# A change to a kernel

A Trainium2 kernel in raw Bass. Each change is traced through the code before it is run; then its result is given, and at the end why.

## The inputs

From the reference program:

~~~python
kernel_name = 'mk_adaln_ffn_d1_seqx_r4_0e0580'
~~~

The reference program's inputs, by name, type and shape:

~~~text
x: float32 [128, 64, 512]
cond_1024: float32 [128, 256]
L0_cond_W3: float32 [256, 512]
L0_cond_b3: float32 [512]
L0_cond_W2: float32 [512, 512]
L0_cond_b2: float32 [512]
L0_ffn_gate_w: float32 [64, 512]
L0_ffn_w_gate: float32 [64, 512, 352]
L0_ffn_w_up: float32 [64, 512, 352]
L0_ffn_w_down: float32 [64, 352, 512]
L0_ffn_sw_gate: float32 [512, 704]
L0_ffn_sw_up: float32 [512, 704]
L0_ffn_sw_down: float32 [704, 512]
~~~

## The kernel

This version passes the check below. Parts that the changes do not touch are left out, as marked.

~~~python
import concourse.bass as bass
from concourse import mybir
from contextlib import ExitStack
F32 = mybir.dt.float32
F32R = mybir.dt.float32r
I32 = mybir.dt.int32
ALU = mybir.AluOpType
ACT = mybir.ActivationFunctionType
AX = mybir.AxisListType.X
P = 128
TOPK = 6
CAP = 64
EXP_UNDERFLOW = -87.3365447
TAKEN = 5.0
SENTINEL = 1.0
def adaln_moe_ffn_kernel(nc, x, cond, W3, b3, W2, b2, gate_w, w_gate, w_up, w_down,
                         sw_gate, sw_up, sw_down, out):
    B, N, D = x.shape
    T = B * N
    Q = cond.shape[1]
    E, _, I = w_gate.shape
    IS = sw_gate.shape[1]
    CH = 512
    NCH = T // CH
    J = CH // P
    KC = D // P
    QC = Q // P
    BPT = P // N
    BPC = CH // N
    NT = IS // P
    TAIL = IS - NT * P
    KT = NT + 1
    GT = 2 * NT + 1
    ROW = D + E
    IT = -(-I // P)
    ITAIL = I - (IT - 1) * P
    NP = E // 2
    NR = CAP // 8
    ND = NCH // 2
    PPC = NP // ND
# ... lines 41 to 43 left out
    table = nc.dram_tensor("table", [T + CAP, ROW], F32, kind="Internal").ap()
    hT = nc.dram_tensor("hT", [ND, P, KC * CH], F32, kind="Internal").ap()
    def chunk_of(v):
        return 2 * v + 1 if v < ND else 2 * (v - ND)
    ctx = ExitStack()
    with ctx:
        arena_bytes = 207 * 1024 + 512
        ctx.enter_context(nc.sbuf_tensor("arena", [P, arena_bytes // 4], F32))
        base = nc.sbuf_base - arena_bytes
        class Place:
            def __init__(self, at):
                self.at = at
            def __call__(self, name, shape, dt=F32):
                n = 4
                for s in shape[1:]:
                    n *= s
                t = nc.alloc_sbuf_tensor_at(name, shape, dt, offset=self.at)
                self.at += -(-n // 32) * 32
                assert self.at <= base + arena_bytes, (name, self.at - base)
                return t
        def sem(name):
            return ctx.enter_context(nc.semaphore(name))
# ... lines 66 to 115 left out
        both = keep("both", [E, 2 * CAP])
# ... lines 117 to 148 left out
        gws = cs("gws", [E, D])
        zrows = hrow[0:CAP, :, :].rearrange("p j d -> p (j d)")
        bank = [ctx.enter_context(nc.psum_tensor(f"bank{i}", [P, 512], F32)) for i in range(8)]
# ... lines 152 to 154 left out
            gate_loaded = sem("gate_loaded")
# ... lines 156 to 166 left out
            stage_split_l = sem("stage_split_l")
# ... lines 168 to 195 left out
            silu_ready = sem("silu_ready")
            prod_ready = sem("prod_ready")
            ah_ready = sem("ah_ready")
            al_ready = sem("al_ready")
# ... lines 200 to 226 left out
        def wait(eng, semaphore, value):
            if value > 0:
                eng.wait_ge(semaphore, value)
# ... lines 230 to 233 left out
        def stage_view(n, k, w):
            return stage[n % 3][:, 0:k * w].rearrange("p (k w) -> p k w", k=k)
# ... lines 236 to 253 left out
        SPLITS = splits_before[len(pieces)]
        assert (GT + J) % 3 == 0
        def xm_tile(t, j):
            return t[:, :, j * P:(j + 1) * P]
        def xm_place(n, j):
            return (prod if n % 2 == 1 and j >= 2 else xm)[:, j % 2, :]
        def logits_bank(n):
            return bank[3] if n % 2 == 0 else bank[6]
        def sums_after(p):
            return 2 * (p + 1) + 2 * min((p + 1) // PPC, ND - 1)
        def down_place(v, j):
            return outst2[:, j % 2, :] if v >= ND and j >= 2 else outst[:, j % 2, :]
        MERGE_STEPS = 1 + 2 * NR
        ROUTE_STEPS = 6
        LAST = NCH - 1
        block = ctx.enter_context(nc.Block())
        @block.sync
        def _(sp):
            def load_x(n):
                if n >= 2:
                    sp.wait_ge(s.xt_filled, J * (n - 1))
                sp.dma_start(x32[:, n % 2, :, :],
                             xf[n * CH:(n + 1) * CH, :].rearrange("(j p) d -> p j d", p=P)).then_inc(x_loaded[n % 2], 16)
            def keep_x(n):
                sp.dma_start(of[n * CH:(n + 1) * CH, :].rearrange("(p r) d -> p (r d)", p=P),
                             xf[n * CH:(n + 1) * CH, :].rearrange("(p r) d -> p (r d)", p=P)).then_inc(s.x_kept, 16)
            def store_hT(u):
                sp.wait_ge(s.cond_taken, KC * (2 * u + 1))
                sp.dma_start(hT[u], h32[:, :, :].rearrange("p k t -> p (k t)")).then_inc(s.hT_stored, 16)
            def load_hT(u):
                sp.wait_ge(s.hT_stored, 16 * (u + 1))
                if u == 0:
                    sp.wait_ge(s.rows_filled, KC * NCH)
                sp.wait_ge(s.hh_ready, KC * (NCH + u))
                sp.wait_ge(s.hl_ready, KC * (NCH + u))
                sp.dma_start(h32[:, :, :].rearrange("p k t -> p (k t)"), hT[u]).then_inc(s.h_loaded, 16)
            def store_rows(n):
                sp.wait_ge(s.rows_taken, KC * (n + 1))
                sp.dma_start(table[n * CH:(n + 1) * CH, 0:D].rearrange("(j p) r -> p j r", p=P),
                             hrow[:, :, :]).then_inc(s.rows_stored, 16)
            def store_scores(n):
                sp.wait_ge(s.scores_ready, n + 1)
                sp.dma_start(table[n * CH:(n + 1) * CH, D:ROW].rearrange("(j p) r -> p j r", p=P),
                             sc[:, n % 2, :, :]).then_inc(scores_stored[n % 2], 16)
            def load_xr(v, j):
                wait(sp, out_stored[j % 2], 16 * (2 * v + j // 2))
                if v == 0 and j < 2:
                    sp.wait_ge(s.stage_split_l, SPLITS)
                at = chunk_of(v) * CH + j * P
                sp.dma_start(outst[:, j % 2, :], xf[at:at + P, :]).then_inc(xr_loaded[j % 2], 16)
            def store_out(v, j):
                sp.wait_ge(s.down_taken, J * v + j + 1)
                at = chunk_of(v) * CH + j * P
                sp.dma_start(of[at:at + P, :], outst[:, j % 2, :]).then_inc(out_stored[j % 2], 16)
            gv = w_gate.rearrange("e (p kc) n -> e p (kc n)", kc=KC)
            uv = w_up.rearrange("e (p kc) n -> e p (kc n)", kc=KC)
            def load_gate(p):
                wait(sp, s.egate_filled, p - 1)
                for e in range(2):
                    sp.dma_start(wg[p % 2][e][:, :], gv[p + NP * e]).then_inc(gate_in[p % 2][e], 16)
            def load_up(p):
                wait(sp, s.eup_filled, p - 1)
                for e in range(2):
                    sp.dma_start(wu[p % 2][e][:, :], uv[p + NP * e]).then_inc(up_in[p % 2][e], 16)
            def load_down(p):
                wait(sp, s.edown_filled, p)
                for e in range(2):
                    src = w_down[p + NP * e]
                    sp.dma_start(wd[e][:, 0:IT - 1, :],
                                 src[0:(IT - 1) * P, :].rearrange("(i p) d -> p i d", p=P)).then_inc(down_in[e], 16)
                    sp.dma_start(wd[e][0:ITAIL, IT - 1, :], src[(IT - 1) * P:I, :]).then_inc(down_in[e], 16)
            sp.dma_start(conds[:, :], cond).then_inc(s.cond_loaded, 16)
            sp.dma_start(w3s[:, :, :], W3.rearrange("(k p) o -> p k o", p=P)).then_inc(s.cond_loaded, 16)
            load_x(0)
            with nc.allow_non_contiguous_dma(reason="two vectors of 512 elements, once"):
                sp.dma_start(b3c[:, :], b3.rearrange("(k p) -> p k", p=P)).then_inc(s.bias_loaded, 16)
                sp.dma_start(b2c[:, :], b2.rearrange("(k p) -> p k", p=P)).then_inc(s.bias_loaded, 16)
            def load_piece(n):
                if n >= 3:
                    sp.wait_ge(s.stage_split_l, splits_before[n - 2])
                for src, dst in pieces[n][0]:
                    sp.dma_start(dst, src).then_inc(stage_loaded[n % 3], 16)
            load_piece(0)
            load_x(1)
            sp.dma_start(gws[:, :], gate_w).then_inc(s.gate_loaded, 16)
            load_piece(1)
            load_piece(2)
            sp.wait_ge(s.zero_rows, 1)
            sp.dma_start(table[T:T + CAP, :], zrows[:, 0:ROW]).then_inc(s.pads_stored, 16)
            sp.dma_start(of[T:T + CAP, :], zrows[:, 0:D]).then_inc(s.pads_stored, 16)
            load_piece(3)
            load_piece(4)
            load_piece(5)
            store_hT(0)
            store_rows(0)
            load_piece(6)
            keep_x(0)
            def body(i):
                a, b, c, d = 2 * i, 2 * i + 1, 2 * i + 2, 2 * i + 3
                if c < NCH:
                    load_x(c)
                if i > 0:
                    store_out(i - 1, 2)
                    load_xr(i - 1, 3)
                store_scores(a)
                store_rows(b)
                if i > 0:
                    store_out(i - 1, 3)
                if c < NCH:
                    load_x(d)
                load_xr(i, 0)
                load_xr(i, 1)
                store_scores(b)
                if c < NCH:
                    store_hT(c // 2)
                    store_rows(c)
                    store_out(i, 0)
                    load_xr(i, 2)
                    store_out(i, 1)
                    keep_x(c)
            for i in range(ND - 1):
                body(i)
            body(ND - 1)
            load_hT(0)
            sp.wait_ge(s.cond_filled, KC * NCH)
            load_gate(0)
            load_up(0)
            sp.wait_ge(s.logits_filled, NCH)
            load_gate(1)
            load_up(1)
            sp.wait_ge(s.rows_stored, 16 * NCH)
            for n in range(2):
                sp.wait_ge(scores_stored[n], 16 * ND)
# ... lines 387 to 408 left out
        def _(pool):
# ... lines 410 to 417 left out
            for n, (_, parts) in enumerate(pieces):
                for k, (h_part, l_part, src) in enumerate(parts):
                    pool.wait_ge(s.stage_split_h, splits_before[n] + k + 1)
                    nc.gpsimd.tensor_tensor(l_part, src, h_part.bitcast(F32),
                                            ALU.subtract).then_inc(s.stage_split_l, 1)
            def gather(p):
                wait(pool, s.y_ready, p - 2)
                nc.gpsimd.indirect_dma_start(
                    out=hg[p % 3][:, :], out_offset=None, in_=table,
                    in_offset=bass.IndirectOffsetOnAxis(ap=idx_pair[:, p:p + 1], axis=0)).then_inc(gathered[p % 3], 16)
            def after_sums(count):
                wait(pool, s.added, 16 * count)
            def scatter(p):
                for e, idx in ((0, idx_pair[0:CAP, p:p + 1]), (1, idx_hi[:, p:p + 1])):
                    pool.wait_ge(s.y_ready, p + 1)
                    after_sums(sums_after(p) - 2 + e)
                    nc.gpsimd.indirect_dma_start(
                        out=of, out_offset=bass.IndirectOffsetOnAxis(ap=idx, axis=0),
                        in_=ysc[p % 3][e * CAP:(e + 1) * CAP, :], in_offset=None,
                        compute_op=ALU.add).then_inc(s.added, 16)
            def add_out(v, half):
                pool.wait_ge(s.down_taken, J * v + 2 * half + 2)
                after_sums(sums_after(PPC * (v - ND) + PPC - 2 if v < 2 * ND - 1 else NP - 1))
                at = chunk_of(v) * CH + 2 * half * P
                nc.gpsimd.dma_start(of[at:at + 2 * P, :].rearrange("(j p) d -> p j d", p=P),
                                    (outst2 if half else outst)[:, :, :],
                                    accum_op=ALU.add).then_inc(s.added, 16)
            pool.wait_ge(s.slots_ready, 1)
            pool.wait_ge(s.rows_stored, 16 * NCH)
            for n in range(2):
                pool.wait_ge(scores_stored[n], 16 * ND)
            pool.wait_ge(s.pads_stored, 32)
            pool.wait_ge(s.xt_filled, J * NCH)
            for p in range(3):
                gather(p)
# ... lines 453 to 465 left out
        def _(act):
            def copy(o, i):
                return nc.scalar.activation(o, i, ACT.Copy)
            def split_xm(n, j):
                if j == 0:
                    wait(act, s.cond_filled, KC * n)
                act.wait_ge(s.xm_ready, J * n + j + 1)
                copy(xm_tile(xmh, j), xm_place(n, j).rearrange("p (k t) -> p k t", k=KC)).then_inc(s.xmh_ready, 1)
            def take_cond(n, oc):
                act.wait_ge(s.cond_filled, KC * n + oc + 1)
                wait(act, s.rows_filled, KC * (n - 1) + oc + 1)
                wait(act, s.hl_ready, KC * (n - 1) + oc + 1)
                if oc == 0:
                    wait(act, s.lraw_filled, n)
                    wait(act, s.gu_filled, GT * (n // 2))
                    wait(act, s.hT_stored, 16 * ((n + 1) // 2))
                nc.scalar.activation(h32[:, oc, :], bank[5 + oc % 2][:, :], ACT.Relu,
                                     bias=b2c[:, oc:oc + 1]).then_inc(s.cond_taken, 1)
                act.wait_ge(s.cond_taken, KC * n + oc + 1)
                copy(hh[:, oc, :], h32[:, oc, :]).then_inc(s.hh_ready, 1)
            def take_rows(n, oc):
                if oc == 0:
                    wait(act, s.rows_stored, 16 * n)
                act.wait_ge(s.rows_filled, KC * n + oc + 1)
                copy(hrow[:, :, oc * P:(oc + 1) * P],
                     bank[7][:, :].rearrange("p (j f) -> p j f", j=J)).then_inc(s.rows_taken, 1)
            def take_lraw(n):
                act.wait_ge(s.lraw_filled, n + 1)
                wait(act, s.logits_filled, n)
                copy(lsb[:, :], bank[5][:, :]).then_inc(s.lraw_taken, 1)
            def exp_scores(n):
                act.wait_ge(s.z_ready, n + 1)
                wait(act, s.scores_ready, n)
                nc.scalar.activation(ez[:, :, :], z[:, :, :], ACT.Exp).then_inc(s.exp_ready, 1)
            def silu(v, i):
                t = min(2 * i, GT - 1)
                act.wait_ge(s.gu_filled, GT * v + t + 1)
                wait(act, s.al_ready, KT * v + i - 1)
                m = TAIL if i == NT else P
                nc.scalar.activation(prod[0:m, i % 2, :], bank[t % 3][0:m, :], ACT.Silu).then_inc(s.silu_ready, 1)
            def split_a(v, i):
                if i == 0:
                    wait(act, s.down_filled, J * v)
                    if v == 0:
                        act.wait_ge(s.stage_split_l, SPLITS)
                act.wait_ge(s.prod_ready, KT * v + i + 1)
                m = TAIL if i == NT else P
                copy(ah[0:m, i, :], prod[0:m, i % 2, :]).then_inc(s.ah_ready, 1)
            def split_piece(n):
                act.wait_ge(stage_loaded[n % 3], 16 * loads_before[n])
                for h_part, _, src in pieces[n][1]:
                    copy(h_part, src).then_inc(s.stage_split_h, 1)
# ... lines 518 to 523 left out
                                          bias=b3c[:, fc:fc + 1])
            op.then_inc(s.q_ready, 1)
            split_piece(0)
            for j in range(J):
                split_xm(0, j)
            act.wait_ge(s.gateT_filled, 1)
            copy(gw2[:, :, 0:E], bank[7][:, 0:KC * E].rearrange("p (k e) -> p k e", k=KC)).then_inc(s.gw2_ready, 1)
            split_piece(1)
            act.wait_ge(s.pads_stored, 32)
            take_cond(0, 0)
            split_piece(2)
            take_cond(0, 1)
            take_rows(0, 0)
            take_cond(0, 2)
            take_rows(0, 1)
            split_piece(3)
            take_cond(0, 3)
            split_xm(1, 0)
            take_rows(0, 2)
            split_xm(1, 1)
            take_rows(0, 3)
            split_xm(1, 2)
            take_lraw(0)
            split_xm(1, 3)
            split_piece(4)
            def body(i):
                a, b, c, d = 2 * i, 2 * i + 1, 2 * i + 2, 2 * i + 3
                v, more = i, 2 * i + 2 < NCH
                take_cond(b, 0)
                exp_scores(a)
                take_cond(b, 1)
                take_rows(b, 0)
                take_cond(b, 2)
                take_rows(b, 1)
                if i == 0:
                    split_piece(5)
                take_cond(b, 3)
                take_rows(b, 2)
                if i == 0:
                    split_piece(6)
                take_rows(b, 3)
                take_lraw(b)
                if more:
                    split_xm(c, 0)
                silu(v, 0)
                if more:
                    split_xm(c, 1)
                split_a(v, 0)
                silu(v, 1)
                if more:
                    split_xm(c, 2)
                else:
                    exp_scores(b)
                split_a(v, 1)
                if more:
                    split_xm(c, 3)
                silu(v, 2)
                split_a(v, 2)
                silu(v, 3)
                split_a(v, 3)
                silu(v, 4)
                split_a(v, 4)
                silu(v, 5)
                split_a(v, 5)
                if more:
                    exp_scores(b)
                    take_cond(c, 0)
                    take_cond(c, 1)
                    take_rows(c, 0)
                    take_cond(c, 2)
                    take_rows(c, 1)
                    take_cond(c, 3)
                    split_xm(d, 0)
                    split_xm(d, 1)
                    take_rows(c, 2)
                    split_xm(d, 2)
                    take_rows(c, 3)
                    split_xm(d, 3)
                    take_lraw(c)
            for i in range(ND):
                body(i)
            def split_h(u):
                act.wait_ge(s.h_loaded, 16 * (u + 1))
                act.wait_ge(s.gu_filled, GT * (ND + u))
                for k in range(KC):
                    copy(hh[:, k, :], h32[:, k, :]).then_inc(s.hh_ready, 1)
            def take_rowsT(p):
                if p < NP:
                    act.wait_ge(s.rowsT_filled, p + 1)
                    copy(hgt[:, :, :], bank[5][:, :].rearrange("p (k t) -> p k t", k=KC)).then_inc(s.rowsT_ready, 1)
            def silu_expert(p):
                act.wait_ge(s.egate_filled, p + 1)
                wait(act, s.eact_ready, p)
                nc.scalar.activation(esilu[:, :], bank[3][:, 0:I], ACT.Silu).then_inc(s.esilu_ready, 1)
            def unit(u):
                v, p = ND + u, PPC * u
                silu(v, 0)
                if u == 0:
                    take_rowsT(0)
                split_a(v, 0)
                silu(v, 1)
                silu_expert(p)
                split_a(v, 1)
                silu(v, 2)
                take_rowsT(p + 1)
                split_a(v, 2)
                silu(v, 3)
                silu_expert(p + 1)
                split_a(v, 3)
                silu(v, 4)
                take_rowsT(p + 2)
                split_a(v, 4)
                silu(v, 5)
                split_a(v, 5)
                silu_expert(p + 2)
                take_rowsT(p + 3)
                split_h(u + 1)
                silu_expert(p + 3)
                take_rowsT(p + 4)
            def last_unit():
                v, p = 2 * ND - 1, NP - PPC
                silu(v, 0)
                split_a(v, 0)
                silu_expert(p)
                silu(v, 1)
                take_rowsT(p + 1)
                split_a(v, 1)
                silu_expert(p + 1)
                silu(v, 2)
                take_rowsT(p + 2)
                split_a(v, 2)
                silu(v, 3)
                silu_expert(p + 2)
                split_a(v, 3)
                take_rowsT(p + 3)
                silu(v, 4)
                silu_expert(p + 3)
                split_a(v, 4)
                silu(v, 5)
                split_a(v, 5)
            split_h(0)
            for u in range(ND - 1):
                unit(u)
            last_unit()
        @block.vector
        def _(dve):
            def lower(o, full, high):
                return nc.vector.tensor_tensor(o, full, high.bitcast(F32), ALU.subtract)
            def take_xt(n, j):
                def xt(q):
                    return bank[3 + q][:, :].rearrange("p (k b t) -> p k b t", k=KC, b=BPT)
                def xm4(q):
                    return xm_place(n, j + q).rearrange("p (k b t) -> p k b t", k=KC, b=BPT)
                def of_batches(t, q):
                    at = n * BPC + (j + q) * BPT
                    return t[:, :, at:at + BPT]
                def spread(t):
                    return t.unsqueeze(3).to_broadcast([P, KC, BPT, N])
                steps = 3 * (J * n + j)
                wait(dve, s.xm_ready, J * n + j)
                for q in range(2):
                    dve.wait_ge(s.xt_filled, J * n + j + q + 1)
                    nc.vector.reduce_sum(vsum[:, q, :, :], xt(q), AX).then_inc(s.vsum_step, 1)
                if n == 0 and j == 0:
                    dve.wait_ge(s.q_ready, 1)
                    nc.vector.tensor_scalar(qnT[:, :, :], qT[:, :, :], float(N), None, ALU.mult).then_inc(s.presets, 1)
                    dve.wait_ge(s.presets, 4)
                for q in range(2):
# ... lines 692 to 698 left out
                    else:
                        wait(dve, s.al_ready, KT * (n // 2))
                    nc.vector.tensor_tensor(xm4(q), xt(q), spread(of_batches(qnT, q)),
                                            ALU.mult).then_inc(s.vsum_step, 1)
                for q in range(2):
                    dve.wait_ge(s.vsum_step, steps + 4 + 2 * q)
                    nc.vector.tensor_tensor(xm4(q), xm4(q), spread(vsum[:, 2 + q, :, :]),
                                            ALU.add).then_inc(s.xm_ready, 1)
            def split_xm(n, j):
                dve.wait_ge(s.xmh_ready, J * n + j + 1)
                lower(xm_tile(xml, j), xm_place(n, j).rearrange("p (k t) -> p k t", k=KC),
                      xm_tile(xmh, j)).then_inc(s.xml_ready, 1)
            def split_h(n, oc):
                dve.wait_ge(s.hh_ready, KC * n + oc + 1)
                lower(hl[:, oc, :], h32[:, oc, :], hh[:, oc, :]).then_inc(s.hl_ready, 1)
            def product(v, i):
                t = min(2 * i + 1, GT - 1)
                dve.wait_ge(s.gu_filled, GT * v + t + 1)
                dve.wait_ge(s.silu_ready, KT * v + i + 1)
                m, up0 = (TAIL, TAIL) if i == NT else (P, 0)
                nc.vector.tensor_tensor(prod[0:m, i % 2, :], bank[t % 3][up0:up0 + m, :], prod[0:m, i % 2, :],
                                        ALU.mult).then_inc(s.prod_ready, 1)
            def split_a(v, i):
                dve.wait_ge(s.ah_ready, KT * v + i + 1)
                if i < NT:
                    lower(al[:, i, :], prod[:, i % 2, :], ah[:, i, :]).then_inc(s.al_ready, 1)
                else:
                    lower(ah[TAIL:P, NT, :], prod[0:TAIL, i % 2, :], ah[0:TAIL, NT, :]).then_inc(s.al_ready, 1)
            def take_down(v, j):
                dve.wait_ge(s.down_filled, J * v + j + 1)
                if v < ND:
                    dve.wait_ge(xr_loaded[j % 2], 16 * (2 * v + j // 2 + 1))
                    nc.vector.tensor_tensor(outst[:, j % 2, :], bank[(GT + j) % 3][:, :], outst[:, j % 2, :],
                                            ALU.add).then_inc(s.down_taken, 1)
                else:
                    u = v - ND
                    if u > 0:
                        dve.wait_ge(s.added, 16 * (sums_after(PPC * (u - 1) + PPC - 2) + 2))
                    elif j < 2:
                        dve.wait_ge(out_stored[j % 2], 32 * ND)
                    nc.vector.tensor_copy(down_place(v, j), bank[(GT + j) % 3][:, :]).then_inc(s.down_taken, 1)
            step = [0]
            def link(op):
                step[0] += 1
                op.then_inc(s.route_step, 1)
                dve.wait_ge(s.route_step, step[0])
# ... lines 745 to 765 left out
            def score(n):
                dve.wait_ge(s.exp_ready, n + 1)
                link(nc.vector.reduce_sum(ssum[:, :], ez[:, :, :], AX))
                link(nc.vector.reciprocal(rsum[:, :], ssum[:, :]))
                wait(dve, scores_stored[n % 2], 16 * (n // 2))
                nc.vector.tensor_tensor(sc[:, n % 2, :, :], ez[:, :, :],
                                        rsum[:, :].unsqueeze(2).to_broadcast([P, J, E]),
                                        ALU.mult).then_inc(s.scores_ready, 1)
            def take_ranksT(i):
                dve.wait_ge(s.ranksT_filled, i + 1)
                wait(dve, s.merge_step, MERGE_STEPS * i)
                nc.vector.tensor_copy(cand[:, CAP:CAP + CH], bank[7][:, :]).then_inc(s.merge_step, 1)
            def merge(i, r):
                eight = first[:, 8 * r:8 * r + 8]
                dve.wait_ge(s.merge_step, MERGE_STEPS * i + 1 + 2 * r)
                nc.vector.max(eight, cand[:, :]).then_inc(s.merge_step, 1)
                dve.wait_ge(s.merge_step, MERGE_STEPS * i + 2 + 2 * r)
                if r < NR - 1:
                    nc.vector.match_replace(cand[:, :], eight, cand[:, :], 0.0).then_inc(s.merge_step, 1)
                else:
                    nc.vector.tensor_copy(cand[:, 0:CAP], first[:, :]).then_inc(s.merge_step, 1)
            def merges(i, rounds):
                for r in rounds:
                    merge(i, r)
            def body(i):
                a, b, c, d = 2 * i, 2 * i + 1, 2 * i + 2, 2 * i + 3
                v, more = i, 2 * i + 2 < NCH
                route(a)
                split_h(b, 0)
                split_h(b, 1)
                score(a)
                split_h(b, 2)
                if i > 0:
                    merge(i - 1, 5)
                split_h(b, 3)
                if i > 0:
                    merge(i - 1, 6)
                    take_down(v - 1, 3)
                    merge(i - 1, 7)
                if not more:
                    last_half(i)
                    return
                take_xt(c, 0)
                route(b)
                split_xm(c, 0)
                product(v, 0)
                split_xm(c, 1)
                split_a(v, 0)
                take_xt(c, 2)
                product(v, 1)
                split_xm(c, 2)
                split_a(v, 1)
                split_xm(c, 3)
                product(v, 2)
                take_ranksT(i)
                split_a(v, 2)
                merge(i, 0)
                merge(i, 1)
                product(v, 3)
                merge(i, 2)
                split_a(v, 3)
                merge(i, 3)
                product(v, 4)
                merge(i, 4)
                split_a(v, 4)
                product(v, 5)
                take_xt(d, 0)
                split_a(v, 5)
                score(b)
                split_h(c, 0)
                split_h(c, 1)
                take_xt(d, 2)
                split_h(c, 2)
                split_h(c, 3)
                split_xm(d, 0)
                split_xm(d, 1)
                split_xm(d, 2)
                split_xm(d, 3)
                take_down(v, 0)
                take_down(v, 1)
                take_down(v, 2)
            def last_half(i):
                b, v = 2 * i + 1, i
                route(b)
                product(v, 0)
                split_a(v, 0)
                score(b)
                take_ranksT(i)
                product(v, 1)
                merge(i, 0)
                split_a(v, 1)
                merge(i, 1)
                merge(i, 2)
                product(v, 2)
                merge(i, 3)
                split_a(v, 2)
                merge(i, 4)
                merge(i, 5)
                product(v, 3)
                merge(i, 6)
                split_a(v, 3)
                merge(i, 7)
                product(v, 4)
                split_a(v, 4)
                product(v, 5)
                split_a(v, 5)
                combine()
                take_down(v, 0)
                slot_ranks()
                take_down(v, 1)
                for k in range(KC):
                    split_h(NCH, k)
                take_down(v, 2)
                slot_rows()
                take_down(v, 3)
            def combine():
                done = [0]
                def then(op):
                    done[0] += 1
                    op.then_inc(s.final_step, 1)
                    dve.wait_ge(s.final_step, done[0])
                dve.wait_ge(s.merge_step, MERGE_STEPS * ND)
                nc.vector.tensor_copy(both[:, 0:CAP], first[0:E, :])
                then(nc.vector.tensor_copy(both[:, CAP:2 * CAP], first[E:P, :]))
                for r in range(NR):
                    eight = final[:, 8 * r:8 * r + 8]
                    then(nc.vector.max(eight, both[:, :]))
                    if r < NR - 1:
                        then(nc.vector.match_replace(both[:, :], eight, both[:, :], 0.0))
            def slot_ranks():
                done = [0]
                def then(op):
                    done[0] += 1
                    op.then_inc(s.rank_step, 1)
                    dve.wait_ge(s.rank_step, done[0])
                for half in range(2):
                    op = nc.vector.tensor_copy(firstp[:, half * CAP:(half + 1) * CAP], final[half * NP:(half + 1) * NP, :])
                then(op)
                then(nc.vector.scalar_tensor_tensor(out=slotp[:, :], in0=firstp[:, :], scalar=0.0, in1=slot_no[:, :],
                                                    op0=ALU.is_equal, op1=ALU.mult))
                nc.vector.tensor_tensor(slotp[:, :], slotp[:, :], firstp[:, :], ALU.subtract).then_inc(s.rank_step, 1)
            def slot_rows():
                dve.wait_ge(s.slots_filled, 1)
                nc.vector.tensor_scalar(idx_pair[:, :], bank[5][:, 0:NP], float(T), None, ALU.add)
                nc.vector.tensor_scalar(idx_hi[:, :], bank[5][0:CAP, NP:2 * NP], float(T), None,
                                        ALU.add).then_inc(s.slots_ready, 1)
# ... lines 912 to 939 left out
            def product_expert(p):
                dve.wait_ge(s.esilu_ready, p + 1)
                dve.wait_ge(s.eup_filled, p + 1)
                wait(dve, s.eactT_filled, p)
                nc.vector.tensor_tensor(eact[:, :], bank[4][:, 0:I], esilu[:, :], ALU.mult).then_inc(s.eact_ready, 1)
            def take_eactT(p):
                dve.wait_ge(s.eactT_filled, p + 1)
                wait(dve, s.edown_filled, p)
                nc.vector.tensor_copy(eactT[:, 0:IT - 1, :],
                                      bank[7][:, 0:(IT - 1) * P].rearrange("p (i t) -> p i t", t=P))
                nc.vector.tensor_copy(eactT[0:ITAIL, IT - 1, :],
                                      bank[7][0:ITAIL, (IT - 1) * P:IT * P]).then_inc(s.eactT_ready, 1)
            def scale_y(p):
                if p < 0:
                    return
                dve.wait_ge(s.edown_filled, p + 1)
                if p >= 3:
                    dve.wait_ge(s.added, 16 * sums_after(p - 3))
                for e in range(2):
                    rows = slice(e * CAP, (e + 1) * CAP)
                    at = D + e * NP + p
                    op = nc.vector.tensor_scalar(ysc[p % 3][rows, :], bank[6][rows, :],
                                                 hg[p % 3][rows, at:at + 1], None, ALU.mult)
                op.then_inc(s.y_ready, 1)
            def unit(u):
                v, p = ND + u, PPC * u
                product(v, 0)
                split_a(v, 0)
                scale_y(p - 1)
                product_expert(p)
                product(v, 1)
                split_a(v, 1)
                take_eactT(p)
                product(v, 2)
                split_a(v, 2)
                scale_y(p)
                product_expert(p + 1)
                product(v, 3)
                split_a(v, 3)
                take_eactT(p + 1)
                product(v, 4)
                product(v, 5)
                split_a(v, 4)
                split_a(v, 5)
                scale_y(p + 1)
                product_expert(p + 2)
                take_down(v, 0)
                take_eactT(p + 2)
                for k in range(KC):
                    split_h(NCH + u + 1, k)
                take_down(v, 1)
                take_down(v, 2)
                scale_y(p + 2)
                product_expert(p + 3)
                take_down(v, 3)
                take_eactT(p + 3)
            def last_unit():
                v, p = 2 * ND - 1, NP - PPC
                product(v, 0)
                split_a(v, 0)
                scale_y(p - 1)
                product_expert(p)
                take_eactT(p)
                product(v, 1)
                split_a(v, 1)
                scale_y(p)
                product_expert(p + 1)
                take_eactT(p + 1)
                product(v, 2)
                split_a(v, 2)
                scale_y(p + 1)
                product_expert(p + 2)
                product(v, 3)
                take_eactT(p + 2)
                split_a(v, 3)
                scale_y(p + 2)
                product_expert(p + 3)
                product(v, 4)
                take_eactT(p + 3)
                split_a(v, 4)
                product(v, 5)
                split_a(v, 5)
                scale_y(p + 3)
                for j in range(J):
                    take_down(v, j)
            for u in range(ND - 1):
                unit(u)
            last_unit()
        @block.tensor
        def _(pe):
            def three(o, st_h, st_l, mv_h, mv_l, first_mm, last_mm):
                nc.tensor.matmul(o, st_h, mv_h, start=first_mm, stop=False)
                nc.tensor.matmul(o, st_h, mv_l, start=False, stop=False)
                return nc.tensor.matmul(o, st_l, mv_h, start=False, stop=last_mm)
            def transpose_x(n, j):
                if j == 0:
                    pe.wait_ge(x_loaded[n % 2], 16 * (n // 2 + 1))
                    wait(pe, s.z_ready, n - 1)
                wait(pe, s.vsum_step, 3 * (J * n + j - 2 - j % 2) + 4 + 2 * (j % 2))
                for k in range(KC):
                    op = nc.tensor.transpose(bank[3 + j % 2][:, k * P:(k + 1) * P],
                                             x32[:, n % 2, j, k * P:(k + 1) * P], ident[:, :])
                op.then_inc(s.xt_filled, 1)
# ... lines 1043 to 1055 left out
            def rows_tile(n, oc):
                pe.wait_ge(s.cond_taken, KC * n + oc + 1)
                wait(pe, s.rows_taken, KC * n + oc)
                if oc == 0 and n >= 2:
                    pe.wait_ge(s.merge_step, MERGE_STEPS * (n // 2 - 1) + 1)
                for j in range(J):
                    op = nc.tensor.transpose(bank[7][:, j * P:(j + 1) * P], h32[:, oc, j * P:(j + 1) * P], ident[:, :])
                op.then_inc(s.rows_filled, 1)
# ... lines 1064 to 1076 left out
            def logits(n):
                pe.wait_ge(s.lraw_taken, n + 1)
                if n % 2 == 0:
                    pe.wait_ge(s.xm_ready, J * (n + 2) - 1)
                else:
                    pe.wait_ge(s.cond_taken, KC * (n + 1))
                for j in range(J):
                    op = nc.tensor.matmul(logits_bank(n)[:, j * E:(j + 1) * E], lsb[:, j * P:(j + 1) * P], fold[:, :],
                                          start=True, stop=True)
                op.then_inc(s.logits_filled, 1)
            def gu_tile(v, t):
                if t == 0:
                    h = KC * (2 * v + 2) if v < ND else KC * (NCH + v - ND + 1)
                    pe.wait_ge(s.hh_ready, h)
                    pe.wait_ge(s.hl_ready, h)
                if t < 3:
                    wait(pe, s.down_taken, J * (v - 1) + t + 2 if v > 0 else 0)
                else:
                    u = t - 3
                    if u % 2 == 0:
                        pe.wait_ge(s.silu_ready, KT * v + u // 2 + 1)
                    else:
                        pe.wait_ge(s.prod_ready, KT * v + u // 2 + 1)
                for k in range(KC):
                    op = three(bank[t % 3][:, :], gu[:, t, 0, k, :], gu[:, t, 1, k, :], hh[:, k, :], hl[:, k, :],
                               k == 0, k == KC - 1)
                op.then_inc(s.gu_filled, 1)
            def ranksT(i):
                pe.wait_ge(s.ranks_ready, 2 * i + 2)
                pe.wait_ge(s.rows_taken, KC * (2 * i + 2))
                for half in range(2):
                    for jj in range(J // 2):
                        c = (half * (J // 2) + jj) * P
                        op = nc.tensor.transpose(
                            bank[7][:, c:c + P],
                            ranks[:, half, 2 * jj:2 * jj + 2, :].rearrange("p j e -> p (j e)"), ident[:, :])
                op.then_inc(s.ranksT_filled, 1)
            def down_tile(v, j):
                if j == 0:
                    pe.wait_ge(s.ah_ready, KT * (v + 1))
                    pe.wait_ge(s.al_ready, KT * (v + 1))
                    if v == 0:
                        pe.wait_ge(s.stage_split_l, SPLITS)
                if j == 3:
                    pe.wait_ge(s.down_taken, J * v + 1)
                o = bank[(GT + j) % 3][:, :]
                t = slice(j * P, (j + 1) * P)
                for k in range(NT):
                    three(o, ah[:, k, t], al[:, k, t], sdh[:, k, :], sdl[:, k, :], k == 0, False)
                nc.tensor.matmul(o, ah[:, NT, t], sdh[:, NT, :], start=False, stop=False)
                op = nc.tensor.matmul(o, ah[:, NT, t], sdl[:, NT, :], start=False, stop=True)
                op.then_inc(s.down_filled, 1)
            pe.wait_ge(s.consts_ident, 2)
            pe.wait_ge(s.cond_loaded, 32)
            for k in range(QC):
                op = nc.tensor.transpose(bank[5][:, k * B:(k + 1) * B], conds[:, k * P:(k + 1) * P], ident[:, :])
            op.then_inc(s.condT_filled, 1)
            pe.wait_ge(s.condT_ready, 1)
            for fc in range(KC):
                for k in range(QC):
                    op = nc.tensor.matmul(bank[6][:, fc * B:(fc + 1) * B], w3s[:, k, fc * P:(fc + 1) * P],
                                          condT[:, k, :], start=(k == 0), stop=(k == QC - 1))
            op.then_inc(s.q_filled, 1)
            transpose_x(0, 0)
            transpose_x(0, 1)
            pe.wait_ge(s.gate_loaded, 16)
            for k in range(KC):
                op = nc.tensor.transpose(bank[7][:, k * E:(k + 1) * E], gws[:, k * P:(k + 1) * P], ident[0:E, 0:E])
            op.then_inc(s.gateT_filled, 1)
            transpose_x(0, 2)
# ... lines 1147 to 1149 left out
            pe.wait_ge(s.q_ready, 1)
            pe.wait_ge(s.stage_split_l, 1)
            cond_tile(0, 0)
            cond_tile(0, 1)
# ... lines 1154 to 1164 left out
            def body(i):
                a, b, c, d = 2 * i, 2 * i + 1, 2 * i + 2, 2 * i + 3
                v, more = i, 2 * i + 2 < NCH
                cond_tile(b, 0)
                logits(a)
                cond_tile(b, 1)
                rows_tile(b, 0)
                cond_tile(b, 2)
                rows_tile(b, 1)
                cond_tile(b, 3)
                rows_tile(b, 2)
                if i > 0:
                    down_tile(v - 1, 3)
                if more:
                    transpose_x(c, 0)
                rows_tile(b, 3)
                if more:
                    transpose_x(c, 1)
                logits_raw(b)
                if i == 0:
                    pe.wait_ge(s.stage_split_l, splits_before[5])
                for t in range(GT):
                    gu_tile(v, t)
                    if t == 0:
                        logits(b)
                    if more and t == 2:
                        transpose_x(c, 2)
                        transpose_x(c, 3)
                    if t == (5 if more else 2):
                        ranksT(i)
                if more:
                    transpose_x(d, 0)
                    transpose_x(d, 1)
                    cond_tile(c, 0)
                    cond_tile(c, 1)
                    rows_tile(c, 0)
                    transpose_x(d, 2)
                    transpose_x(d, 3)
                    cond_tile(c, 2)
                    rows_tile(c, 1)
                    cond_tile(c, 3)
                    rows_tile(c, 2)
                    down_tile(v, 0)
                    rows_tile(c, 3)
                    logits_raw(c)
                    down_tile(v, 1)
                    down_tile(v, 2)
            for i in range(ND):
                body(i)
            def rowsT(p):
                if p >= NP:
                    return
                pe.wait_ge(gathered[p % 3], 16 * (p // 3 + 1))
                wait(pe, s.rowsT_ready, p)
                v = hg[p % 3][:, 0:D].rearrange("t (p k) -> t k p", k=KC)
                for k in range(KC):
                    op = nc.tensor.transpose(bank[5][:, k * P:(k + 1) * P], v[:, k, :], ident[:, :])
                op.then_inc(s.rowsT_filled, 1)
            def expert_gate_up(p):
# ... lines 1224 to 1226 left out
                if p == 0:
                    pe.wait_ge(s.z_ready, NCH)
                    pe.wait_ge(s.xm_ready, J * NCH)
                for w, o, came, free, filled in ((wg, bank[3], gate_in, s.esilu_ready, s.egate_filled),
                                                 (wu, bank[4], up_in, s.eact_ready, s.eup_filled)):
# ... lines 1232 to 1240 left out
            def actT(p):
                pe.wait_ge(s.eact_ready, p + 1)
                wait(pe, s.eactT_ready, p)
                for it in range(IT):
                    m = ITAIL if it == IT - 1 else P
                    op = nc.tensor.transpose(bank[7][0:m, it * P:(it + 1) * P], eact[:, it * P:it * P + m], ident[:, :])
                op.then_inc(s.eactT_filled, 1)
# ... lines 1248 to 1261 left out
            def experts(p):
                expert_down(p - 1)
                expert_gate_up(p)
            def turn(p):
                actT(p)
                rowsT(p + 1)
            def unit(u):
                v, p = ND + u, PPC * u
                gu_tile(v, 0)
                if u == 0:
                    rowsT(0)
                gu_tile(v, 1)
                gu_tile(v, 2)
                experts(p)
                gu_tile(v, 3)
                gu_tile(v, 4)
                turn(p)
                gu_tile(v, 5)
                gu_tile(v, 6)
                experts(p + 1)
                gu_tile(v, 7)
                gu_tile(v, 8)
                turn(p + 1)
                gu_tile(v, 9)
                gu_tile(v, 10)
                experts(p + 2)
                down_tile(v, 0)
                turn(p + 2)
                down_tile(v, 1)
                down_tile(v, 2)
                experts(p + 3)
                down_tile(v, 3)
                turn(p + 3)
            def last_unit():
                v, p = 2 * ND - 1, NP - PPC
                gu_tile(v, 0)
                gu_tile(v, 1)
                experts(p)
                gu_tile(v, 2)
                turn(p)
                gu_tile(v, 3)
                experts(p + 1)
                gu_tile(v, 4)
                turn(p + 1)
                gu_tile(v, 5)
                gu_tile(v, 6)
                experts(p + 2)
                gu_tile(v, 7)
                turn(p + 2)
                gu_tile(v, 8)
                experts(p + 3)
                gu_tile(v, 9)
                turn(p + 3)
                gu_tile(v, 10)
                experts(NP)
                for j in range(J):
                    down_tile(v, j)
            v = ND - 1
            down_tile(v, 0)
            down_tile(v, 1)
            down_tile(v, 2)
            pe.wait_ge(s.rank_step, 3)
            nc.tensor.transpose(bank[5][:, 0:NP], slotp[:, :], ident[0:NP, 0:NP])
            nc.tensor.transpose(bank[5][0:CAP, NP:2 * NP], slotp[:, CAP:P],
                                ident[0:NP, 0:NP]).then_inc(s.slots_filled, 1)
            down_tile(v, 3)
            pe.wait_ge(s.slots_ready, 1)
            for u in range(ND - 1):
                unit(u)
            last_unit()
_INS = ['x', 'cond_1024', 'L0_cond_W3', 'L0_cond_b3', 'L0_cond_W2', 'L0_cond_b2', 'L0_ffn_gate_w',
        'L0_ffn_w_gate', 'L0_ffn_w_up', 'L0_ffn_w_down', 'L0_ffn_sw_gate', 'L0_ffn_sw_up', 'L0_ffn_sw_down']
def kernel(**inputs):
# ... lines 1335 to 1340 left out
    for name in _INS:
        a = _np.ascontiguousarray(inputs[name])
        arrays[f"in_{name}_dram"] = a
        args.append(nc.dram_tensor(f"in_{name}_dram", a.shape, _mybir.dt.from_np(a.dtype), kind="ExternalInput").ap())
    b, n, d = inputs['x'].shape
    args.append(nc.dram_tensor("out_0_dram", (b * n + CAP, d), _mybir.dt.float32, kind="ExternalOutput").ap())
# ... lines 1347 to 1350 left out
~~~

## The check

Each version is built for the chip and then run in the instruction-level simulator with its race detector on. The run must end, and the outputs must be finite and agree with the reference within bounds. A version can fail by a data race, a semaphore race, a deadlock, NaN or inf, wrong values, a read of memory that it has not written, or a refusal by the build. The simulator fills memory that was never written with NaN and refuses most reads of bytes that still belong to an earlier tile.

## Change 1, to the kernel above

~~~diff
--- before.py
+++ after.py
@@ -333,9 +333,9 @@
                     sp.wait_ge(s.stage_split_l, splits_before[n - 2])
                 for src, dst in pieces[n][0]:
                     sp.dma_start(dst, src).then_inc(stage_loaded[n % 3], 16)
+            sp.dma_start(gws[:, :], gate_w).then_inc(s.gate_loaded, 16)
             load_piece(0)
             load_x(1)
-            sp.dma_start(gws[:, :], gate_w).then_inc(s.gate_loaded, 16)
             load_piece(1)
             load_piece(2)
             sp.wait_ge(s.zero_rows, 1)
@@ -343,16 +343,16 @@
             sp.dma_start(of[T:T + CAP, :], zrows[:, 0:D]).then_inc(s.pads_stored, 16)
             load_piece(3)
             load_piece(4)
+            load_x(2)
             load_piece(5)
             store_hT(0)
             store_rows(0)
             load_piece(6)
-            keep_x(0)
             def body(i):
                 a, b, c, d = 2 * i, 2 * i + 1, 2 * i + 2, 2 * i + 3
-                if c < NCH:
-                    load_x(c)
                 if i > 0:
+                    if c < NCH:
+                        load_x(c)
                     store_out(i - 1, 2)
                     load_xr(i - 1, 3)
                 store_scores(a)
@@ -363,6 +363,8 @@
                     load_x(d)
                 load_xr(i, 0)
                 load_xr(i, 1)
+                if i == 0:
+                    keep_x(0)
                 store_scores(b)
                 if c < NCH:
                     store_hT(c // 2)
@@ -536,15 +538,13 @@
             take_rows(0, 0)
             take_cond(0, 2)
             take_rows(0, 1)
+            take_cond(0, 3)
+            for j in range(J):
+                split_xm(1, j)
+            take_rows(0, 2)
+            take_lraw(0)
+            take_rows(0, 3)
             split_piece(3)
-            take_cond(0, 3)
-            split_xm(1, 0)
-            take_rows(0, 2)
-            split_xm(1, 1)
-            take_rows(0, 3)
-            split_xm(1, 2)
-            take_lraw(0)
-            split_xm(1, 3)
             split_piece(4)
             def body(i):
                 a, b, c, d = 2 * i, 2 * i + 1, 2 * i + 2, 2 * i + 3
@@ -648,17 +648,17 @@
                 silu(v, 1)
                 take_rowsT(p + 1)
                 split_a(v, 1)
+                silu(v, 2)
                 silu_expert(p + 1)
-                silu(v, 2)
+                split_a(v, 2)
                 take_rowsT(p + 2)
-                split_a(v, 2)
                 silu(v, 3)
                 silu_expert(p + 2)
                 split_a(v, 3)
                 take_rowsT(p + 3)
                 silu(v, 4)
+                split_a(v, 4)
                 silu_expert(p + 3)
-                split_a(v, 4)
                 silu(v, 5)
                 split_a(v, 5)
             split_h(0)
@@ -875,8 +875,8 @@
                 take_down(v, 1)
                 for k in range(KC):
                     split_h(NCH, k)
+                slot_rows()
                 take_down(v, 2)
-                slot_rows()
                 take_down(v, 3)
             def combine():
                 done = [0]
@@ -1004,23 +1004,24 @@
                 split_a(v, 1)
                 scale_y(p)
                 product_expert(p + 1)
+                product(v, 2)
                 take_eactT(p + 1)
-                product(v, 2)
                 split_a(v, 2)
                 scale_y(p + 1)
                 product_expert(p + 2)
                 product(v, 3)
                 take_eactT(p + 2)
                 split_a(v, 3)
+                product(v, 4)
+                split_a(v, 4)
                 scale_y(p + 2)
                 product_expert(p + 3)
-                product(v, 4)
-                take_eactT(p + 3)
-                split_a(v, 4)
                 product(v, 5)
                 split_a(v, 5)
+                take_eactT(p + 3)
+                take_down(v, 0)
                 scale_y(p + 3)
-                for j in range(J):
+                for j in range(1, J):
                     take_down(v, j)
             for u in range(ND - 1):
                 unit(u)
@@ -1112,17 +1113,20 @@
                             ranks[:, half, 2 * jj:2 * jj + 2, :].rearrange("p j e -> p (j e)"), ident[:, :])
                 op.then_inc(s.ranksT_filled, 1)
             def down_tile(v, j):
-                if j == 0:
-                    pe.wait_ge(s.ah_ready, KT * (v + 1))
-                    pe.wait_ge(s.al_ready, KT * (v + 1))
-                    if v == 0:
-                        pe.wait_ge(s.stage_split_l, SPLITS)
+                if j == 0 and v == 0:
+                    pe.wait_ge(s.stage_split_l, SPLITS)
                 if j == 3:
                     pe.wait_ge(s.down_taken, J * v + 1)
                 o = bank[(GT + j) % 3][:, :]
                 t = slice(j * P, (j + 1) * P)
                 for k in range(NT):
+                    if j == 0:
+                        pe.wait_ge(s.al_ready, KT * v + k + 1)
+                        if k == 0:
+                            pe.wait_ge(s.silu_ready, KT * v + NT)
                     three(o, ah[:, k, t], al[:, k, t], sdh[:, k, :], sdl[:, k, :], k == 0, False)
+                if j == 0:
+                    pe.wait_ge(s.al_ready, KT * (v + 1))
                 nc.tensor.matmul(o, ah[:, NT, t], sdh[:, NT, :], start=False, stop=False)
                 op = nc.tensor.matmul(o, ah[:, NT, t], sdl[:, NT, :], start=False, stop=True)
                 op.then_inc(s.down_filled, 1)
@@ -1300,21 +1304,22 @@
                 gu_tile(v, 2)
                 turn(p)
                 gu_tile(v, 3)
+                gu_tile(v, 4)
                 experts(p + 1)
-                gu_tile(v, 4)
+                gu_tile(v, 5)
                 turn(p + 1)
-                gu_tile(v, 5)
                 gu_tile(v, 6)
                 experts(p + 2)
                 gu_tile(v, 7)
                 turn(p + 2)
                 gu_tile(v, 8)
+                gu_tile(v, 9)
                 experts(p + 3)
-                gu_tile(v, 9)
+                gu_tile(v, 10)
                 turn(p + 3)
-                gu_tile(v, 10)
+                down_tile(v, 0)
                 experts(NP)
-                for j in range(J):
+                for j in range(1, J):
                     down_tile(v, j)
             v = ND - 1
             down_tile(v, 0)
~~~

### Trace

1. Hunks, in order.
 - SP: the `gws` load (`gate_loaded`) goes ahead of `load_piece(0)` and `load_x(1)`.
 - SP: `load_x(2)` (x32 slot 0, `x_loaded[0]`) goes between pieces 4 and 5. `keep_x(0)` (`of`, `x_kept`) leaves the prologue, and `load_x(c)` in the body runs only for i>0.
 - SP body: `keep_x(0)` at i==0, after `load_xr(i, 1)`.
 - ACT prologue: `take_cond(0,3)`, all four `split_xm(1,j)`, `take_rows(0,2)`, `take_lraw(0)`, `take_rows(0,3)`, then pieces 3 and 4.
 - ACT `last_unit`: `silu`/`split_a` change places with `silu_expert`/`take_rowsT`.
 - DVE `last_half`: `slot_rows()` (bank 5, idx_pair) comes before `take_down(v,2)`.
 - DVE `last_unit`: reordered, with `take_down(v,0)` before the last `scale_y`.
 - PE `down_tile`: for j==0 the full ah/al waits become per-k `al_ready` waits and a `silu_ready` wait.
 - PE `last_unit`: gu tiles come earlier, and `down_tile(v,0)` precedes `experts(NP)`.

2. Sizes. `unit` handles p..p+3, so PPC=4. `first[E:P]` copied into E rows gives E=64, so NP=32, ND=8, NCH=16. `gu_tile` runs to t=10, so GT=11, NT=5, KT=6. Gate/up banks are t%3. Down banks are (11+j)%3 = 2,0,1,2.

3. Does the earlier `gws` load write bytes still in use? The two calls it passes have no wait (`if n >= 2`, `if n >= 3`), so nothing ordered it behind another engine before. The same transfers are in flight together. `pe.wait_ge(s.gate_loaded, 16)` is unchanged. No hazard is added.

4. `load_x(2)` waits `xt_filled >= 4`. Its slot, x32[:,0], is read by the four transposes of chunk 0, so the wait covers the overwrite. `x_loaded[0]` is already 16 at that point, because `transpose_x(0,0)` waited for it; two loads are never in flight on that semaphore. Can the wait block SP? The transposes need `vsum_step` 4 and 6, from `take_xt(0,0)`, which needs `q_ready`. The cond, bias and x loads were issued before, and `gws` too. Pieces 0 to 4 are issued ahead. Piece 5 then waits `splits_before[3]`, while ACT does piece 2 after `take_cond(0,0)`. No printed predecessor of xt_filled=4 needs piece 5. Chunk 2 is loaded exactly once: the body's copy is skipped at i=0. For i=1..6 the body loads 4..14; at i=7, c=16 is skipped.

5. `keep_x(0)` still runs once, followed by `keep_x(2)` to `keep_x(14)`: eight increments of 16, as before. `store_out` for v<8 targets chunks 2v+1, which are odd, while keep_x targets even chunks. It now sits behind `load_xr(0,0)`, whose SPLITS wait needs only pieces already issued. The consumers of `x_kept` are in omitted lines; the total and its place long before the scatters are unchanged in kind.

6. ACT prologue: `take_cond(0,3)` waits `cond_filled >= 4`. The cond tiles use banks 5 and 6 alternately; slots for oc 0..2 are already taken. `split_xm(1,0)` waits `cond_filled >= 4` too, satisfied. `split_xm(1,1..3)` wait `xm_ready` 6,7,8, so all of `take_xt(1,0)` and `take_xt(1,2)` must finish before `take_rows(0,2)`.

7. Could that form a cycle? `rows_tile(0,3)` waits `rows_taken >= 3`, which is `take_rows(0,2)`. If PE put `transpose_x(1,2)` or `transpose_x(1,3)` behind `rows_tile(0,3)`, ACT and PE would block each other. The PE prologue (1154 to 1164) is omitted, and take_xt is partly omitted. The printed steady body issues `transpose_x(d,2)` and `transpose_x(d,3)` before `cond_tile(c,2)`, well ahead of `rows_tile(c,3)`, but that does not prove the prologue's order. The old ACT order had `take_rows(0,3)` before `split_xm(1,2)`, so it does not exclude the cycle. This remains an open risk with no printed line making it happen.

8. `take_lraw(0)` before `take_rows(0,3)`: `rows_tile(0,3)` needs only rows_taken 3, already given, so either PE order of logits_raw(0) and rows_tile(0,3) proceeds on the printed waits. logits_raw itself is omitted. Pieces 3 and 4 later: piece 6 waits `splits_before[4]`, after `store_rows(0)`, which waits rows_taken 4. ACT gives rows_taken 4 and then splits piece 3. The body's `gu_tile` waits `splits_before[5]`, which follows. `take_cond(1,0)` waits hT_stored 16, and SP reaches `store_hT(0)` before piece 6. No cycle.

9. `down_tile`, j=0. Bank 2 last held t=8, read by `silu(v,4)`; before that, t=5, read by product 2. `silu_ready >= 6v+5` covers t=8 and comes before the first matmul. Product 2 is covered because `gu_tile` t=8 waited for prod_ready 6v+3. For ah[:,k] and al[:,k], `al_ready >= 6v+k+1` is incremented by DVE after its wait on `ah_ready 6v+k+1`, so dropping the direct ah wait loses nothing. For k=NT the wait is 6v+6, covering both `ah[0:TAIL]` by ACT and `ah[TAIL:P]` by DVE.

10. j=1 writes bank 0 (t=9, product 4) and j=2 bank 1 (t=10, product 5). PE has passed al_ready 6v+6, which follows both. j=3 keeps its `down_taken` wait. The next split into ah waits `down_filled 4v+4`, so the early reads cannot be overwritten. A wait inside an accumulation group does not touch the written bits, and no other PE write to bank 2 intervenes.

11. `slot_rows()` earlier: it waits `slots_filled`, incremented after down tiles 0..2 and `rank_step >= 3`. None of those needs `take_down(v,2)`. `slot_ranks()` precedes it on DVE. Tile 3 needs only `down_taken 4v+1`. Bank 5 is not overwritten until `slots_ready`. Closed.

12. Last unit, v=15, p=28. g0, g1, silu0, prod0, experts(28), pe(28), g2, actT(28), take_eactT(28) proceed. g3 and g4 need silu0 and prod0. ACT does silu1, take_rowsT(29), split 1, silu2 (al_ready 91), then silu_expert(29). PE has experts(29) after g4, and rowsT(29) was filled in turn(28). g5 precedes turn(29), so DVE's prod2 before take_eactT(29) has its operands. actT(29) needs product_expert(29), which comes before prod2.

13. ACT split 2 needs prod2, then take_rowsT(30) lets experts(30) go. g6 needs prod1; silu3 follows. product_expert(30), g7, prod3, actT(30), take_eactT(30) proceed. g8 needs prod2 and g9 needs silu3, both before experts(31). DVE's prod4 needs g9 and silu4: available. ACT split 4 precedes silu_expert(31), while DVE split 4 precedes product_expert(31): consistent. g10 needs prod3, then silu5, prod5, split 5. actT(31) needs product_expert(31), already done. take_eactT(31) follows.

14. `down_tile(15,0)` needs al_ready 96: done. `take_down(15,0)` waits added >= 16*(sums_after(26)+2) = 16*(54+12+2) = 16*68. This counts pairs through 26 and chunk 14's add_outs, none needing scale_y(31). scatter(27)'s first wait is 70-2=68, which matches. expert_down(31) needs take_eactT(31), placed before that take. The omitted expert_down presumably also needs bank 6 free; scale_y(30) is already issued. scale_y(31) then waits sums_after(28), reachable.

15. Buffers there: eact is rewritten after `eactT_filled p`, bank 7 after `eactT_ready`, and eactT after `edown_filled p`; all waits travel with their helpers. gu banks likewise: t=4 waits product 0, t=9 silu 3, t=10 product 3.

16. Weighing: the riskiest new access is the early down matmul into bank 2, closed by `pe.wait_ge(s.silu_ready, KT * v + NT)` with the per-k `al_ready`. The one open point is the cycle of step 7, in omitted PE prologue lines. The printed lines show no fault, so the forecast is a pass.

Verdict before the run: it passes the check (chance of passing: 85 in 100).

### Result

The version passed the check.

## Why change 1 passed

A near version failed with a data race:

~~~text
PsumBankConflict: PSUM bank conflict (core 0): PE WRITE(bank2) and the earlier Activation READ(bank2) both use PSUM bank 2, partitions 0-31, and nothing orders them: the earlier instruction is Activation instruction #398 and engine PE is only synchronized with Activation instructions through #396.
Prior Instruction I-2417 : ACT Activation wait:S[al_ready]>=45 out=[dt.float32@prod_55_set:[[1024, 128], [1, 512]]] in=[dt.float32@bank2_set:[[512, 128], [1, 512]], 0, 1, 0] func=ActivationFunctionType.Silu  update:S[silu_ready]++1
[cut]
~~~

From that version to this one:

~~~diff
--- before.py
+++ after.py
@@ -344,14 +344,14 @@
             load_piece(3)
             load_piece(4)
+            load_x(2)
             load_piece(5)
             store_hT(0)
             store_rows(0)
             load_piece(6)
-            keep_x(0)
             def body(i):
                 a, b, c, d = 2 * i, 2 * i + 1, 2 * i + 2, 2 * i + 3
-                if c < NCH:
-                    load_x(c)
                 if i > 0:
+                    if c < NCH:
+                        load_x(c)
                     store_out(i - 1, 2)
                     load_xr(i - 1, 3)
@@ -364,4 +364,6 @@
                 load_xr(i, 0)
                 load_xr(i, 1)
+                if i == 0:
+                    keep_x(0)
                 store_scores(b)
                 if c < NCH:
@@ -1121,4 +1123,6 @@
                     if j == 0:
                         pe.wait_ge(s.al_ready, KT * v + k + 1)
+                        if k == 0:
+                            pe.wait_ge(s.silu_ready, KT * v + NT)
                     three(o, ah[:, k, t], al[:, k, t], sdh[:, k, :], sdl[:, k, :], k == 0, False)
                 if j == 0:
~~~

The change lets `down_tile(v, 0)` start before all of `ah`/`al` is ready, while bank 2 may still hold gate tile t=8. With GT=11 the bank is (11+0)%3 = 2, the same as 8%3, and `silu(v, 4)` reads it.

The near version's first matmul waited only for `al_ready` 6v+1. The message names an Activation Silu waiting `al_ready>=45`. In `silu(v, i)` that value is `KT * v + i - 1`, with i from 0 to 5, so 45 gives only v=7, i=4 (42+3), and t=8 is in bank 2 as the message says. PE was synchronized only through Activation #396, and the Silu is #398. That fits `silu(7, 3)` as #396, which `gu_tile` t=9 waits for, with a copy between. The PE write is likely the first matmul of `down_tile(7, 0)`; the message does not print it.

This version adds `pe.wait_ge(s.silu_ready, KT * v + NT)`, here 47, which is exactly the increment of `silu(7, 4)`. The operands stay covered by `al_ready` 6v+k+1, since DVE signals it only after its own `ah_ready` wait. The old code was protected by the full `KT * (v + 1)` waits.

The deciding rule, in the message and in the Trainium skill's PSUM page: PE and ScalarE accesses to one bank and quadrant must be ordered. The `load_x`/`keep_x` hunks do not touch that bank.

On a chip. No chip run of this version is shown, and a pass in the simulator leaves that open.

The trace in hindsight. The forecast was right. Step 9 decided it: bank 2, last reader `silu(v,4)`, covered by `silu_ready >= 6v+5`; the near run confirms exactly that. Step 14 is false in "chunk 14's add_outs": the count 68 includes the add_outs of v=14, whose chunk is 2*(14-8) = 12; chunk 14 belongs to v=15 and is added later. The wait value 16*68 itself recounts correctly. Steps 7 and 8 rested on the omitted PE prologue, `take_xt` and `logits_raw`; step 14 guessed at `expert_down` with "presumably". The passing run settles the possible cycle of step 7: it does not occur.

To carry over. When a coarse wait before a matmul group is split into per-operand waits, list what the coarse wait also ordered, above all the last reader of the PSUM bank the group writes, and check that a remaining wait covers that reader.
